# A change to a kernel

A Trainium2 kernel in Tile for eight cores. Each change is traced through the code before it is run; then its result is given, and at the end why.

## The inputs

From the reference program:

~~~python
kernel_name = 'mk_audio_tower_d1_tok_audfeat512_r4_3d3e04'
~~~

The reference program's inputs, by name, type and shape, before any split over the cores:

~~~text
x: bfloat16 [32, 375, 128]
L0_tok_W: bfloat16 [128, 640]
L0_tok_b: bfloat16 [128]
L0_tok_gamma: bfloat16 [128]
L0_tok_beta: bfloat16 [128]
L0_attn_Wqkv: bfloat16 [128, 384]
L0_attn_bqkv: bfloat16 [384]
L0_attn_Wout: bfloat16 [128, 128]
L0_attn_bout: bfloat16 [128]
L0_attn_ln_gamma: bfloat16 [128]
L0_attn_ln_beta: bfloat16 [128]
L0_attn_decay_logits: bfloat16 [8]
L0_ffn_gate_w: bfloat16 [8, 128]
L0_ffn_w1: bfloat16 [8, 128, 128]
L0_ffn_b1: bfloat16 [8, 128]
L0_ffn_w2: bfloat16 [8, 128, 128]
L0_ffn_b2: bfloat16 [8, 128]
L0_ffn_sw1: bfloat16 [128, 128]
L0_ffn_sb1: bfloat16 [128]
L0_ffn_sw2: bfloat16 [128, 128]
L0_ffn_sb2: bfloat16 [128]
~~~

## The kernel

This version passes the check below. Parts that the changes do not touch are left out, as marked.

~~~python
import random
from concourse import mybir
import concourse.bass as bass
from concourse.libnrt import PhysicalAddress, get_dma_mask_from_physical, logical_to_physical_core_id
F32 = mybir.dt.float32
BF = mybir.dt.bfloat16
AF = mybir.ActivationFunctionType
OP = mybir.AluOpType
AX = mybir.AxisListType
ET = mybir.EngineType
NB = 4
T = 371
TP = 384
EPS = 1e-5
def input_shard_spec():
    return {"x": (("core_a", "core_b", "hbm"), None, None)}
class Graph:
    NBANK = 7
    TICK = 3413.0
    def __init__(self):
        self.ops = []
        self.writers = {}
        self.readers = {}
        self.psrefs = {}
        self.bank = {}
    def op(self, eng, dur, fn, r=(), w=(), ps=(), lat=0, bias=0, alt=(), cols=None, after=()):
        i = len(self.ops)
        deps = set(after)
        for s in tuple(r) + tuple(ps):
            deps.update(self.writers.get(s, ()))
        for s in tuple(w):
            deps.update(self.writers.get(s, ()))
            deps.update(self.readers.get(s, ()))
        for s in r:
            self.readers.setdefault(s, set()).add(i)
        for s in tuple(w) + (tuple(ps) if eng == "PE" else ()):
            self.writers.setdefault(s, set()).add(i)
        for s in ps:
            self.psrefs.setdefault(s, set()).add(i)
        ch = [(eng, dur, fn)] + list(alt)
        self.ops.append(dict(ch=ch, deps=sorted(deps), ps=tuple(ps), lat=lat, bias=bias, after=after,
                             cols=dur * 1.2 if cols is None else cols))
        return i
    @staticmethod
    def hop(a, b):
        if a == b:
            return 0 if a == "PE" else 130
        if a == "PE":
            return 200
        if b == "PE":
            return 175
        return 150
    def schedule(self, gain, win, seed=0, jitter=0.0):
        rng = random.Random(seed)
        n = len(self.ops)
        succ = [[] for _ in range(n)]
        for i, o in enumerate(self.ops):
            for d in o["deps"]:
                succ[d].append(i)
        cp = [0.0] * n
        for i in range(n - 1, -1, -1):
            o = self.ops[i]
            cp[i] = o["ch"][0][1] * (0.6 if o["ch"][0][0] == "PE" else 1.0) + max(
                [(o["lat"] or self.hop(o["ch"][0][0], self.ops[s]["ch"][0][0])) + cp[s] for s in succ[i]], default=0)
        pri = [cp[i] + gain * self.ops[i]["bias"] + rng.uniform(-jitter, jitter) for i in range(n)]
        left = [len(o["deps"]) for o in self.ops]
# ... lines 67 to 75 left out
        while ready:
# ... lines 77 to 123 left out
            free[eng] = end
            done[i] = (end, eng, o["lat"])
            for s in o["ps"]:
                psleft[s] -= 1
                if not psleft[s]:
                    banks[held.pop(s)] = end + (175 if eng != "PE" else 0)
            ready.discard(i)
            order.append((t, i, c, fill))
            for s in succ[i]:
                left[s] -= 1
                if not left[s]:
                    ready.add(s)
        assert len(order) == n
        return max(d[0] for d in done), order, bankof
    def emit(self, trials, filler):
        best = None
        for tr in trials:
            res = self.schedule(*tr)
            if best is None or res[0] < best[0]:
                best = res
        self.bank = best[2]
        for t, i, c, fill in best[1]:
            for _ in range(fill):
                filler()
            self.ops[i]["ch"][c][2]()
        return best[0]
def kernel(tc, ins, outs):
    nc = tc.nc
    out = outs[0]
    V, S, G, P = nc.vector, nc.scalar, nc.gpsimd, nc.tensor
    x = ins["x"]
    g = Graph()
    op = g.op
    with (
        tc.sbuf_pool(name="const", bufs=1) as cp,
        tc.psum_pool(name="ps", bufs=1) as pp,
        tc.tile_pool(name="dr", bufs=1, space=bass.MemoryType.DRAM) as dr,
    ):
        S.preload_act_table_set("natural_log_exp_and_others")
        banks = [pp.tile([128, 512], F32, name=f"bank{k}") for k in range(8)]
        fz = cp.tile([128, 256], BF, name="fz")
        def ps(sym, p, shape, dt=F32):
            ap = banks[g.bank[sym]][:]
            if dt is BF:
                ap = ap.bitcast(BF)
            n = 1
            for d in shape:
                n *= d
            ap = ap[0:p, 0:n]
            if len(shape) == 2:
                ap = ap.rearrange("p (a b) -> p a b", b=shape[1])
            elif len(shape) == 3:
                ap = ap.rearrange("p (a b c) -> p a b c", b=shape[1], c=shape[2])
            return ap
        def sb(name, shape, dt=BF):
            return cp.tile(shape, dt, name=name)
        def row(name):
            return ins[name][:].rearrange("(o c) -> o c", o=1)
        x_sb = sb("x_sb", [125, NB, 3, 128])
        wt_raw = sb("wt_raw", [128, 640])
        vecA = sb("vecA", [3, 128])
        vecs = sb("vecs", [32, 128])
        wqkv_raw = sb("wqkv_raw", [128, 384])
        wout_raw = sb("wout_raw", [128, 128])
        bvrow = sb("bvrow", [1, 128])
        gam3 = sb("gam3", [3, 128])
        dec_bc = sb("dec_bc", [128, 8])
        w1 = sb("w1", [128, 9, 128])
        w2 = sb("w2", [128, 9, 128])
        b2 = sb("b2", [9, 128])
        ident = sb("ident", [128, 128])
        ones_row = sb("ones_row", [1, 128])
        ocol = sb("ocol", [128, 1])
        mask01 = sb("mask01", [128, 128])
        cmat = sb("cmat", [128, 128])
        bmask = sb("bmask", [128, 8, 17])
        emask = sb("emask", [128, 2], F32)
        sel = sb("sel", [3, 3, 128])
        selg = sb("selg", [3, 3, 128])
        sel9 = sb("sel9", [9, 8, 128])
        tix = sb("tix", [128, 3, 8], F32)
        lbase = sb("lbase", [128, 8], F32)
        lnb = sb("lnb", [128, 8], F32)
        lt0 = sb("lt0", [128, 3, 8], F32)
        LT = sb("LT", [128, 3, 8], F32)
        epst = sb("epst", [128, 3, 8], F32)
        LTb = sb("LTb", [128, 3, 8, 16])
        WT = sb("WT", [128, 5, 128])
        colA = sb("colA", [128, 4], F32)
        cols = sb("cols", [128, 32], F32)
        colk = sb("colk", [128, 1], F32)
        r = sb("r", [128, NB, TP])
        bst = sb("bst", [128, NB, 6], F32)
        xT = sb("xT", [128, NB, 375])
        mv = sb("mv", [128, 2], F32)
        wq = sb("wq", [128, 384])
        rs_ = sb("rs_", [128, 1], F32)
        wz = sb("wz", [128, 128])
# ... lines 222 to 231 left out
        xi = []
        def dma(q, eng, o, i, r=(), w=(), lat=2200, bias=0):
            k = op(q, 400, lambda: eng.dma_start(out=o, in_=i), r=r, w=w, lat=lat, bias=bias,
                   after=() if bias or q != "SP" else tuple(xi))
            if bias and q == "SP":
                xi.append(k)
        with tc.collective(replica_groups=[list(range(8))], shared_outs=[allst[:], land[:]], sems=1 + NB) as cc:
            for b in range(0, NB, 2):
                dma("SP", nc.sync, x_sb[:, b:b + 2], xv[:, b:b + 2], w=[f"x{b}", f"x{b + 1}"], bias=99)
            dma("ACT", S, wt_raw[:], ins["L0_tok_W"][:, :], w=["wt"], lat=2500, bias=99)
            dma("ACT", S, vecA[0:1, :], row("L0_tok_b"), w=["vecA0"])
            dma("SP", nc.sync, vecA[1:2, :], row("L0_tok_gamma"), w=["vecA1"])
            dma("SP", nc.sync, vecA[2:3, :], row("L0_tok_beta"), w=["vecA2"])
            op("DVE", 80, lambda: V.memset(vecs[:], 0.0), w=["vecs"])
            VS = []
            def vload(a, b, src):
                VS.append(f"vecs{a}")
                dma("SP", nc.sync, vecs[a:b, :], src, r=["vecs"], w=[f"vecs{a}"])
            vload(3, 5, ins["L0_attn_bqkv"][0:256].rearrange("(o c) -> o c", o=2))
            vload(23, 24, row("L0_attn_ln_beta"))
            dma("SP", nc.sync, wqkv_raw[:], ins["L0_attn_Wqkv"][:, :], w=["wqkvr"])
            vload(22, 23, row("L0_attn_bout"))
            vload(14, 22, ins["L0_ffn_gate_w"][:, :])
            dma("SP", nc.sync, bvrow[:], ins["L0_attn_bqkv"][256:384].rearrange("(o c) -> o c", o=1), w=["bvrow"])
            dma("SP", nc.sync, wout_raw[:], ins["L0_attn_Wout"][:, :], w=["woutr"])
            vload(5, 6, row("L0_ffn_sb1"))
            vload(6, 14, ins["L0_ffn_b1"][:, :])
            dma("SP", nc.sync, w1[:, 0:8], ins["L0_ffn_w1"][:, :, :].rearrange("e h f -> h e f"), w=["w1"], lat=4000)
            dma("SP", nc.sync, w1[:, 8], ins["L0_ffn_sw1"][:, :], w=["w1s"])
            dma("SP", nc.sync, w2[:, 0:8], ins["L0_ffn_w2"][:, :, :].rearrange("e f h -> f e h"), w=["w2"], lat=4000)
            dma("SP", nc.sync, w2[:, 8], ins["L0_ffn_sw2"][:, :], w=["w2s"])
            dma("SP", nc.sync, b2[0:8, :], ins["L0_ffn_b2"][:, :], w=["b2"])
            dma("SP", nc.sync, b2[8:9, :], row("L0_ffn_sb2"), w=["b2s"])
            def mk_ident():
                G.memset(ident[:], 1.0)
                G.affine_select(out=ident[:], in_=ident[:], compare_op=OP.is_equal, fill=0.0, base=0,
                                pattern=[[1, 128]], channel_multiplier=-1)
            op("POOL", 400, mk_ident, w=["ident"])
            op("POOL", 600, lambda: G.dma_start(out=dec_bc[:], in_=ins["L0_attn_decay_logits"][:].partition_broadcast(128)),
               w=["dec"], lat=2500)
            op("POOL", 600, lambda: G.dma_start(out=gam3[:], in_=ins["L0_attn_ln_gamma"][:].partition_broadcast(3)),
               w=["gam3"], lat=2500)
            op("DVE", 80, lambda: V.memset(r[:, :, T:TP], 0.0), w=["rpad"])
            op("DVE", 150, lambda: V.memset(ones_row[:], 1.0), w=["ones_row"])
            op("DVE", 20, lambda: V.memset(ocol[:], 1.0 / 128), w=["ocol"])
            op("DVE", 20, lambda: V.memset(epsc[:], EPS), w=["epsc"])
            def mk_mask():
                G.memset(mask01[:], 1.0)
                G.affine_select(out=mask01[:], in_=mask01[:], compare_op=OP.is_ge, fill=0.0, base=0,
                                pattern=[[1, 128]], channel_multiplier=-1)
            op("POOL", 400, mk_mask, w=["mask01"])
            def mk_bmask():
                G.memset(bmask[:], 1.0)
                G.affine_select(out=bmask[:], in_=bmask[:], compare_op=OP.is_ge, fill=0.0, base=0,
                                pattern=[[-16, 8], [0, 17]], channel_multiplier=1)
                G.affine_select(out=bmask[:], in_=bmask[:], compare_op=OP.is_ge, fill=0.0, base=15,
                                pattern=[[16, 8], [0, 17]], channel_multiplier=-1)
            op("POOL", 750, mk_bmask, w=["bmask"])
            def mk_emask():
                for w in range(2):
                    V.tensor_reduce(out=emask[:, w:w + 1], in_=bmask[:, w:8:2, 0:1].rearrange("p h o -> p o h"),
                                    op=OP.add, axis=AX.X)
            op("DVE", 150, mk_emask, r=["bmask", "bst0"], w=["emask"])
            op("DVE", 110, lambda: V.tensor_scalar(cmat[:], ident[:], -1.0 / 128, None, OP.add), r=["ident"], w=["cmat"])
            op("DVE", 470, lambda: V.tensor_copy(sel[:], ident[0:3, 0:3].unsqueeze(2).to_broadcast([3, 3, 128])),
               r=["ident", "bst0"], w=["sel"])
            op("POOL", 2000, lambda: G.tensor_copy(sel9[:], ident[0:9, 0:8].unsqueeze(2).to_broadcast([9, 8, 128])),
               r=["ident", "allst"], w=["sel9"])
            op("DVE", 280, lambda: V.tensor_tensor(selg[:], sel[:], gam3[:].unsqueeze(1).to_broadcast([3, 3, 128]), OP.mult),
               r=["sel", "gam3"], w=["selg"])
            op("POOL", 110, lambda: G.iota(tix[:], pattern=[[128, 3], [0, 8]], base=0, channel_multiplier=1,
                                           allow_small_or_imprecise_dtypes=True), w=["tix"])
            op("ACT", 100, lambda: S.activation(lbase[:], dec_bc[:], AF.Exp, scale=-1.0), r=["dec", "bst0"], w=["lbase"])
            op("ACT", 100, lambda: S.activation(lnb[:], lbase[:], AF.Ln, bias=1.0), r=["lbase"], w=["lnb"])
            op("DVE", 100, lambda: V.tensor_tensor(lt0[:], tix[:], lnb[:].unsqueeze(1).to_broadcast([128, 3, 8]), OP.mult),
               r=["tix", "lnb"], w=["lt0"])
            op("ACT", 110, lambda: S.activation(LT[:], lt0[:], AF.Exp), r=["lt0"], w=["LT"])
            op("DVE", 85, lambda: V.tensor_scalar(epst[:], LT[:], 4.0 * EPS, None, OP.mult), r=["LT"], w=["epst"])
            op("DVE", 280, lambda: V.tensor_copy(LTb[:], LT[:].unsqueeze(3).to_broadcast([128, 3, 8, 16])),
               r=["LT"], w=["LTb"])
            def t_w():
                pw = ps("pw", 128, [5, 128], BF)
                for i in range(5):
                    P.transpose(pw[:, i, :], wt_raw[:, i * 128:(i + 1) * 128], ident[:])
            op("PE", 540, t_w, r=["wt", "ident"], ps=["pw"], bias=20)
            op("DVE", 400, lambda: V.tensor_copy(WT[:], ps("pw", 128, [5, 128], BF)), ps=["pw"], w=["WT"], bias=20)
            op("PE", 30, lambda: P.transpose(ps("pva", 128, [4], BF)[:, 0:3], vecA[:], ident[0:3, 0:3]),
               r=["vecA0", "vecA1", "vecA2", "ident"], ps=["pva"])
            op("DVE", 80, lambda: V.tensor_copy(colA[:, 0:3], ps("pva", 128, [4], BF)[:, 0:3]), ps=["pva"], w=["colA"])
            op("PE", 30, lambda: P.transpose(ps("pv", 128, [32], BF), vecs[:], ident[0:32, 0:32]),
               r=VS + ["ident", "r1"], ps=["pv"])
            op("DVE", 100, lambda: V.tensor_copy(cols[:], ps("pv", 128, [32], BF)), ps=["pv"], w=["cols"])
            op("DVE", 70, lambda: V.tensor_scalar(colk[:], cols[:, 3:4], 1.0, None, OP.add), r=["cols"], w=["colk"])
            op("PE", 160, lambda: P.matmul(ps("pq", 128, [384]), cmat[:], wqkv_raw[:], start=True, stop=True),
               r=["cmat", "wqkvr", "r2"], ps=["pq"])
            op("ACT", 371, lambda: S.copy(wq[:], ps("pq", 128, [384])), ps=["pq"], w=["wq"], alt=[("DVE", 465, lambda: V.tensor_copy(wq[:], ps("pq", 128, [384])))])
            def mk_wz():
                V.tensor_reduce(out=rs_[:], in_=wout_raw[:], op=OP.add, axis=AX.X)
                V.tensor_scalar(rs_[:], rs_[:], 1.0 / 128, None, OP.mult)
                V.tensor_scalar(wz[:], wout_raw[:], rs_[:, 0:1], None, OP.subtract)
            op("DVE", 550, mk_wz, r=["woutr", "bst1"], w=["wz"])
            op("DVE", 80, lambda: V.tensor_copy(colb[:, 0:9], cols[:, 14:23]), r=["cols"], w=["colb"])
            op("PE", 30, lambda: P.matmul(ps("pgc", 128, [9]), cmat[:], colb[:, 0:9], start=True, stop=True),
               r=["cmat", "colb"], ps=["pgc"])
            def cp_g():
                V.tensor_copy(gateT[:], ps("pgc", 128, [9])[:, 0:8])
                V.tensor_copy(boc[:], ps("pgc", 128, [9])[:, 8:9])
            op("DVE", 150, cp_g, ps=["pgc"], w=["gateT", "boc"])
            for e in range(0, 9, 3):
                def mm_w1(e=e):
                    P.matmul(ps(f"pw1{e}", 128, [384]), cmat[:], w1[:, e:e + 3, :].rearrange("p e f -> p (e f)"),
                             start=True, stop=True)
                op("PE", 160, mm_w1, r=["w1", "w1s", "cmat", "r3"], ps=[f"pw1{e}"])
                op("ACT", 371, lambda e=e: S.copy(w1c[:, e:e + 3, :].rearrange("p e f -> p (e f)"), ps(f"pw1{e}", 128, [384])),
                   ps=[f"pw1{e}"], w=[f"w1c{e}"], alt=[("DVE", 465, lambda e=e: V.tensor_copy(
                       w1c[:, e:e + 3, :].rearrange("p e f -> p (e f)"), ps(f"pw1{e}", 128, [384])))])
            for b in range(NB):
                def t_x(b=b):
                    px = ps(f"px{b}", 128, [3, 128], BF)
                    for j in range(3):
                        P.transpose(px[:, j, 0:125], x_sb[:, b, j, :], ident[0:125, 0:125])
                op("PE", 320, t_x, r=[f"x{b}", "ident"], ps=[f"px{b}"], bias=20)
                def c_x(b=b):
                    o = xT[:, b, :].rearrange("f (p j) -> f p j", j=3)
                    i = ps(f"px{b}", 128, [3, 128], BF)[:, :, 0:125].rearrange("f j p -> f p j")
                    return o, i
                op("ACT", 363, lambda c_x=c_x: S.copy(*c_x()), alt=[("DVE", 455, lambda c_x=c_x: V.tensor_copy(*c_x()))], ps=[f"px{b}"], w=[f"xT{b}"], bias=20)
                def m_x(b=b):
                    ph = ps(f"ph{b}", 128, [T])
                    for i in range(5):
                        P.matmul(ph, WT[:, i, :], xT[:, b, i:i + T], start=(i == 0), stop=(i == 4))
# ... lines 363 to 366 left out
            def xchg():
                cc.remote_dma_broadcast_einops(allst[:], bst[:].rearrange("p b f -> p (b f)"), remote_sem=cc.sems[0],
                                               repeat="R p f -> S p R f")
                cc.wait_inc(cc.sems[0], 16, acquire=[allst[:]])
# ... lines 371 to 373 left out
            op("ACT", 100, lambda: S.activation(gv[:, 2:3], gv[:, 3:4], AF.Exp, scale=-0.5), r=["gv3"], w=["gv2"], bias=20)
            op("DVE", 70, lambda: V.tensor_scalar(gv[:, 1:2], mv[:, 0:1], -1.0, None, OP.mult), r=["mv"], w=["gv1"], bias=20)
            op("DVE", 70, lambda: V.tensor_tensor(ad[:, 0:1], gv[:, 2:3], colA[:, 1:2], OP.mult), r=["gv2", "colA"], w=["ad0"], bias=20)
            op("DVE", 70, lambda: V.scalar_tensor_tensor(ad[:, 1:2], ad[:, 0:1], gv[:, 1:2], colA[:, 2:3], OP.mult, OP.add),
               r=["ad0", "gv1", "colA"], w=["ad"], bias=20)
            op("DVE", 70, lambda: V.tensor_tensor(ad[:, 2:3], ad[:, 1:2], cols[:, 23:24], OP.add), r=["ad", "cols"], w=["ad2"])
            def batch(b):
                bi = NB - 1 - b
                N = lambda s: f"{s}.{b}"
                def t(name, shape, dt=BF):
                    return cp.tile(shape, dt, name=f"{name}_{b}")
                def o(eng, dur, fn, r=(), w=(), ps_=(), lat=0, alt=(), cols=None):
                    glob = {"ad", "cols", "colA", "colk", "ident", "ocol", "sel", "selg", "wq", "LT", "LTb", "epst", "bvrow",
                            "ones_row", "emask", "mask01", "bmask", "wz", "boc", "gateT", "w1c0", "w1c3", "w1c6", "w2", "w2s",
                            "b2", "b2s", "rpad", "ad0", "ad2", "r0", "sel9"}
                    f_ = lambda L: [s if s in glob else N(s) for s in L]
                    op(eng, dur, fn, r=f_(r), w=f_(w), ps=f_(ps_), lat=lat, bias=bi, alt=alt, cols=cols)
                def rstd_ops(src, n, p, name, srcsym):
                    lnv = t(name + "l", [p, n], F32)
                    rr = t(name, [p, n])
                    o("ACT", 96, lambda: S.activation(lnv[:], src, AF.Ln), r=[srcsym], w=[name + "l"])
                    o("ACT", 96, lambda: S.activation(rr[:], lnv[:], AF.Exp, scale=-0.5), r=[name + "l"], w=[name])
                    return rr
                def bcast_ops(rr, rsym, p, sl, slsym, name):
                    rT = t(name + "T", [3, p])
                    o("PE", 60, lambda: P.transpose(ps(N(name + "t"), 3, [p], BF), rr[:], ident[0:p, 0:p]),
                      r=[rsym, "ident"], ps_=[name + "t"])
                    o("DVE", 131, lambda: V.tensor_copy(rT[:], ps(N(name + "t"), 3, [p], BF)), ps_=[name + "t"], w=[name + "T"])
                    def f():
                        prs = ps(N(name), 128, [3, p])
                        for j in range(3):
                            P.matmul(prs[:, j, :], sl[:, j, :], rT[:], start=True, stop=True)
                    o("PE", 280, f, r=[name + "T", slsym], ps_=[name])
                    return lambda: ps(N(name), 128, [3 * p])
                def meanvar_ops(src, srcq, w, name, s1, s2):
                    ss = t(name + "s", [w, 3], F32)
                    ve = t(name + "v", [w, 3], F32)
                    def f():
                        pst = ps(N(name), w, [3, 2])
                        for j in range(3):
                            P.matmul(pst[:, j, 0:1], src[:, j * w:(j + 1) * w], ocol[:], start=True, stop=True)
                            P.matmul(pst[:, j, 1:2], srcq[:, j * w:(j + 1) * w], ocol[:], start=True, stop=True)
                    o("PE", 180, f, r=[s1, s2, "ocol"], ps_=[name], cols=6)
                    o("ACT", 75, lambda: S.activation(ss[:], ps(N(name), w, [3, 2])[:, :, 0], AF.Square), ps_=[name], w=[name + "s"])
                    o("DVE", 75, lambda: V.scalar_tensor_tensor(ve[:], ps(N(name), w, [3, 2])[:, :, 1], EPS, ss[:], OP.add, OP.subtract),
                      r=[name + "s"], ps_=[name], w=[name + "v"])
                    return ve[:]
                h = t("h", [128, TP])
                hr = t("hr", [128, 372])
                hq = t("hq", [128, TP])
                xh = t("xh", [128, TP])
                big1 = t("big1", [128, 9 * 372])
                E2 = big1[:, 0:2 * TP].rearrange("p (w t) -> p w t", w=2)
# ... lines 427 to 434 left out
                A = big2[:].rearrange("p (i j w t) -> p i j w t", j=3, i=4, w=2)
                hc = big2[:, 0:8 * 372].rearrange("p (e t) -> p e t", e=8)
                vp = t("vp", [128, 3, 8, 17])
                o("DVE", 85, lambda: V.tensor_copy(vp[:, :, :, 16], LT[:]), r=["LT"], w=["vp1"])
                o("DVE", 290, lambda: V.tensor_scalar(h[:], r[:, b, :], ad[:, 0:1], ad[:, 1:2], OP.mult, OP.add),
                  r=["ad", "ad0", "r", "rpad"], w=["h"],
                  alt=[("ACT", 510, lambda: S.activation(h[:], r[:, b, :], AF.Identity, scale=ad[:, 0:1], bias=ad[:, 1:2]))])
                o("DVE", 270, lambda: V.tensor_tensor(hq[:], h[:], h[:], OP.mult), r=["h"], w=["hq"],
                  alt=[("ACT", 415, lambda: S.activation(hq[:], h[:], AF.Square))])
                ve = meanvar_ops(h, hq, 128, "l1", "h", "hq")
                rs1 = rstd_ops(ve, 3, 128, "rs1", "l1v")
                prs = bcast_ops(rs1, "rs1", 128, sel, "sel", "b1")
                o("DVE", 470, lambda: V.tensor_tensor(xh[:], prs(), h[:], OP.mult), r=["h"], ps_=["b1"], w=["xh"])
                for w in (1, 0):
                    pn = f"pqk{w}"
                    o("PE", 320, lambda w=w, pn=pn: P.matmul(ps(N(pn), 128, [TP]), wq[:, w * 128:(w + 1) * 128], xh[:],
                                                            start=True, stop=True), r=["xh", "wq"], ps_=[pn])
                    o("ACT", 464, lambda w=w, pn=pn: S.activation(E2[:, w, :], ps(N(pn), 128, [TP]), AF.Exp,
                                                                  bias=cols[:, 3 + w:4 + w]), r=["cols"], ps_=[pn], w=[f"E{w}"])
                    o("DVE", 170, lambda w=w: V.tensor_scalar(Em[:, w, :], E2[:, w, :], 1.0, None, OP.min),
                      r=[f"E{w}"], w=[f"Em{w}"])
                    if w == 1:
                        o("ACT", 464, lambda w=w, pn=pn: S.activation(Rk, ps(N(pn), 128, [TP]), AF.Relu,
                                                                      bias=cols[:, 3 + w:4 + w]), r=["cols"], ps_=[pn], w=["Rk"])
                        o("POOL", 864, lambda: G.tensor_tensor(f[:, 1, :], Em[:, 1, :], Rk, OP.add), r=["Em1", "Rk"], w=["f1"],
                          alt=[("DVE", 270, lambda: V.tensor_tensor(f[:, 1, :], Em[:, 1, :], Rk, OP.add))])
                    else:
                        o("DVE", 530, lambda w=w, pn=pn: V.scalar_tensor_tensor(f[:, 0, :], ps(N(pn), 128, [TP]), colk[:, 0:1],
                                                                               Em[:, 0, :], OP.add, OP.max),
                          r=["Em0", "colk"], ps_=[pn], w=["f0"])
                def mm_v():
                    pvv = ps(N("pvv"), 128, [3, 128])
                    for j in range(3):
                        P.matmul(pvv[:, j, :], xh[:, j * 128:(j + 1) * 128], wq[:, 256:384], start=True, stop=False)
                        P.matmul(pvv[:, j, :], ones_row[:], bvrow[:], start=False, stop=True)
                o("PE", 900, mm_v, r=["xh", "wq", "ones_row", "bvrow"], ps_=["pvv"])
                o("DVE", 470, lambda: V.tensor_tensor(vp[:, :, :, 0:16],
                                                      ps(N("pvv"), 128, [3, 128]).rearrange("p j (h f) -> p j h f", f=16),
                                                      LTb[:], OP.mult), r=["LTb"], ps_=["pvv"], w=["vp"])
                for w in range(2):
                    o("DVE", 229, lambda w=w: V.tensor_scalar(qm[:, w, :], f[:, 0, :], emask[:, w:w + 1], None, OP.mult),
                      r=["f0", "emask"], w=[f"qm{w}"])
                def t_k():
                    pkt = ps(N("pkt"), 128, [2, 128], BF)
                    for j in range(2):
                        P.transpose(pkt[:, j, :], f[:, 1, j * 128:(j + 1) * 128], ident[:])
                o("PE", 214, t_k, r=["f1", "ident"], ps_=["pkt"])
                o("ACT", 264, lambda: S.copy(kt[:], ps(N("pkt"), 128, [2, 128], BF)), ps_=["pkt"], w=["kt"],
                  alt=[("DVE", 330, lambda: V.tensor_copy(kt[:], ps(N("pkt"), 128, [2, 128], BF)))])
                def mm_s():
                    pS = ps(N("pS"), 128, [2, 136])
                    v0 = vp[:, 0].rearrange("p h f -> p (h f)")
                    v1 = vp[:, 1].rearrange("p h f -> p (h f)")
                    P.matmul(pS[:, 0, :], kt[:, 0, :], v0, start=True, stop=True)
                    P.matmul(pS[:, 1, :], kt[:, 0, :], v0, start=True, stop=False)
                    P.matmul(pS[:, 1, :], kt[:, 1, :], v1, start=False, stop=True)
                o("PE", 330, mm_s, r=["kt", "vp", "vp1"], ps_=["pS"])
                o("DVE", 350, lambda: V.tensor_tensor(Sb[:], ps(N("pS"), 128, [2, 136]),
                                                      bmask[:].rearrange("p h f -> p (h f)").unsqueeze(1).to_broadcast([128, 2, 136]),
                                                      OP.mult), r=["bmask"], ps_=["pS"], w=["Sb"])
                for i, js in ((0, (0, 1)), (2, (0, 1)), (1, (0, 1)), (3, (0, 1)), (0, (2,)), (2, (2,)), (1, (2,)), (3, (2,))):
                    nj = len(js)
                    pn = f"pA{i}{js[0]}"
                    def mm_a(i=i, js=js, nj=nj, pn=pn):
                        pA = ps(N(pn), 128, [nj, 2, 128])
                        for k, j in enumerate(js):
                            P.matmul(pA[:, k], f[32 * i:32 * i + 32, 1, j * 128:(j + 1) * 128],
                                     qm[32 * i:32 * i + 32, :, j * 128:(j + 1) * 128], start=True, stop=True,
                                     tile_position=(32 * i, 0))
                    o("PE", 215 * nj, mm_a, r=["f1", "qm0", "qm1"], ps_=[pn])
                    mk = mask01[:].unsqueeze(1).to_broadcast([128, 2 * nj, 128])
                    Ao = A[:, i, js[0]:js[0] + nj].rearrange("p j w t -> p (j w) t")
                    An = [f"A{j}{i}" for j in js]
                    if i < 2:
                        o("DVE", 65 + 267 * nj, lambda Ao=Ao, pn=pn, mk=mk, nj=nj: V.tensor_tensor(
                            Ao, ps(N(pn), 128, [2 * nj, 128]), mk, OP.mult), r=["mask01"], ps_=[pn], w=An)
                    else:
                        at = t(f"at{i}{js[0]}", [128, 2 * nj, 128])
                        o("ACT", 51 + 214 * nj, lambda at=at, pn=pn, nj=nj: S.copy(at[:], ps(N(pn), 128, [2 * nj, 128])),
                          ps_=[pn], w=["at" + pn])
                        o("POOL", 90 + 530 * nj, lambda at=at, Ao=Ao, mk=mk: G.tensor_tensor(Ao, at[:], mk, OP.mult),
                          r=["mask01", "at" + pn], w=An,
                          alt=[("DVE", 65 + 135 * nj, lambda at=at, Ao=Ao, mk=mk: V.tensor_tensor(Ao, at[:], mk, OP.mult))])
                for j in range(3):
                    def mm_o(j=j):
                        po = ps(N("po"), 128, [24, 17]).rearrange("p (j h) f -> p j h f", h=8)
                        if j:
                            P.matmul(po[:, j].rearrange("p h f -> p (h f)"), f[:, 0, j * 128:(j + 1) * 128], Sb[:, j - 1, :],
                                     start=True, stop=False, skip_group_check=True)
                        for hd in range(8):
                            P.matmul(po[:, j, hd, :], A[:, hd // 2, j, hd % 2, :], vp[:, j, hd, :],
                                     start=(j == 0), stop=True, skip_group_check=True)
# ... lines 527 to 531 left out
                o("DVE", 95, lambda: V.tensor_tensor(den[:], pov()[:, :, :, 16], epst[:], OP.add), r=["epst"], ps_=["po"], w=["den"])
                o("DVE", 220, lambda: V.reciprocal(rec[:], den[:]), r=["den"], w=["rec"])
                o("DVE", 470, lambda: V.tensor_tensor(on[:], pov()[:, :, :, 0:16], rec[:].unsqueeze(3).to_broadcast([128, 3, 8, 16]),
                                                      OP.mult), r=["rec"], ps_=["po"], w=["on"])
                oT = t("oT", [128, TP])
                def t_o():
                    pot = ps(N("pot"), 128, [3, 128], BF)
                    for j in range(3):
                        P.transpose(pot[:, j, :], on[:, j].rearrange("p h f -> p (h f)"), ident[:])
                o("PE", 320, t_o, r=["on", "ident"], ps_=["pot"])
                o("ACT", 371, lambda: S.copy(oT[:], ps(N("pot"), 128, [3 * 128], BF)), ps_=["pot"], w=["oT"],
                  alt=[("DVE", 465, lambda: V.tensor_copy(oT[:], ps(N("pot"), 128, [3 * 128], BF)))])
                zs = t("zs", [128, 372])
                zq = t("zq", [128, 372])
                o("PE", 310, lambda: P.matmul(ps(N("pzz"), 128, [372]), wz[:], oT[:, 0:372], start=True, stop=True),
                  r=["wz", "oT"], ps_=["pzz"])
                o("ACT", 454, lambda: S.activation(zs[:], ps(N("pzz"), 128, [372]), AF.Identity, bias=boc[:, 0:1]),
                  r=["boc"], ps_=["pzz"], w=["zs"],
                  alt=[("DVE", 520, lambda: V.tensor_scalar(zs[:], ps(N("pzz"), 128, [372]), boc[:, 0:1], None, OP.add))])
                o("DVE", 263, lambda: V.tensor_tensor(zq[:], zs[:], zs[:], OP.mult), r=["zs"], w=["zq"],
                  alt=[("ACT", 405, lambda: S.activation(zq[:], zs[:], AF.Square))])
                def mm_zv():
                    pzv = ps(N("pzv"), 124, [3])
                    for j in range(3):
                        P.matmul(pzv[:, j:j + 1], zq[:, j * 124:(j + 1) * 124], ocol[:], start=True, stop=True)
                o("PE", 90, mm_zv, r=["zq", "ocol"], ps_=["pzv"])
                zv = t("zv", [124, 3], F32)
                o("DVE", 75, lambda: V.tensor_scalar(zv[:], ps(N("pzv"), 124, [3]), EPS, None, OP.add), ps_=["pzv"], w=["zv"])
# ... lines 560 to 564 left out
                o("DVE", 286, lambda: V.tensor_scalar(hr[:], r[:, b, 0:372], ad[:, 0:1], ad[:, 2:3], OP.mult, OP.add),
                  r=["ad2", "ad0", "r", "rpad"], w=["hr"])
                o("DVE", 460, lambda: V.tensor_tensor(t1[:], prz(), zs[:], OP.mult), r=["zs"], ps_=["b2c"], w=["t1"])
                o("DVE", 263, lambda: V.tensor_tensor(h2[:], t1[:], hr[:], OP.add), r=["t1", "hr"], w=["h2"])
                o("DVE", 263, lambda: V.tensor_tensor(h2q[:], h2[:], h2[:], OP.mult), r=["h2"], w=["h2q"],
                  alt=[("ACT", 405, lambda: S.activation(h2q[:], h2[:], AF.Square))])
                ve2 = meanvar_ops(h2, h2q, 124, "l2", "h2", "h2q")
                r2 = rstd_ops(ve2, 3, 124, "r2", "l2v")
                pr2 = bcast_ops(r2, "r2", 124, sel, "sel", "b3")
                x2 = t("x2", [128, 372])
                o("DVE", 460, lambda: V.tensor_tensor(x2[:], pr2(), h2[:], OP.mult), r=["h2"], ps_=["b3"], w=["x2"])
                def mm_g():
                    pg = ps(N("pg"), 124, [3, 8])
                    for j in range(3):
                        P.matmul(pg[:, j, :], x2[:, j * 124:(j + 1) * 124], gateT[:], start=True, stop=True)
                o("PE", 90, mm_g, r=["x2", "gateT"], ps_=["pg"])
                m8 = t("m8", [124, 3, 8], F32)
                dl = t("dl", [124, 3, 8], F32)
                ge = t("ge", [124, 3, 8], F32)
                ex = t("ex", [124, 3, 8], F32)
                em = t("em", [124, 3, 8], F32)
                zz = t("zz", [124, 2, 3], F32)
                dn = t("dn", [124, 3], F32)
                rd = t("rd", [124, 3], F32)
                cw = t("cw", [124, 3, 9])
                cT = t("cT", [9, 372])
                C = t("C", [128, 8, 372])
                cdr = dr.tile([8, 372], BF, name=f"cdr_{b}")
                o("DVE", 35, lambda: V.memset(cw[:], 1.0), r=["r"], w=["cw"])
                pgv = lambda: ps(N("pg"), 124, [3, 8])
                for j in range(3):
                    o("DVE", 73, lambda j=j: V.max(out=m8[:, j, :], in_=pgv()[:, j, :]), ps_=["pg"], w=[f"m8{j}"])
                ms = ["m80", "m81", "m82"]
                o("DVE", 94, lambda: V.tensor_tensor(dl[:], pgv(), m8[:, :, 0:1].to_broadcast([124, 3, 8]), OP.subtract),
                  r=ms, ps_=["pg"], w=["dl"])
                o("ACT", 113, lambda: S.activation(ex[:], dl[:], AF.Exp), r=["dl"], w=["ex"])
                o("DVE", 94, lambda: V.tensor_tensor(ge[:], pgv(), m8[:, :, 1:2].to_broadcast([124, 3, 8]), OP.is_ge),
                  r=ms, ps_=["pg"], w=["ge"])
                o("DVE", 94, lambda: V.tensor_tensor(em[:], ge[:], ex[:], OP.mult), r=["ge", "ex"], w=["em"])
                o("DVE", 94, lambda: V.tensor_reduce(out=zz[:, 0], in_=ex[:], op=OP.add, axis=AX.X), r=["ex"], w=["zz0"])
                o("DVE", 94, lambda: V.tensor_reduce(out=zz[:, 1], in_=em[:], op=OP.add, axis=AX.X), r=["em"], w=["zz1"])
                o("DVE", 72, lambda: V.scalar_tensor_tensor(dn[:], zz[:, 0], 1e-20, zz[:, 1], OP.mult, OP.add), r=["zz0", "zz1"], w=["dn"])
                o("DVE", 88, lambda: V.reciprocal(rd[:], dn[:]), r=["dn"], w=["rd"])
                o("DVE", 94, lambda: V.tensor_tensor(cw[:, :, 0:8], em[:], rd[:].unsqueeze(2).to_broadcast([124, 3, 8]), OP.mult),
                  r=["em", "rd"], w=["cw"])
                def t_c():
                    pct = ps(N("pct"), 9, [3, 124], BF)
                    for j in range(3):
                        P.transpose(pct[:, j, :], cw[:, j, :], ident[0:124, 0:124])
                o("PE", 320, t_c, r=["cw", "ident"], ps_=["pct"])
                o("ACT", 361, lambda: S.copy(cT[:], ps(N("pct"), 9, [372], BF)), ps_=["pct"], w=["cT"],
                  alt=[("DVE", 455, lambda: V.tensor_copy(cT[:], ps(N("pct"), 9, [372], BF)))])
                if b != NB - 1:
                    o("SP", 600, lambda: nc.sync.dma_start(out=cdr[:], in_=cT[0:8, :]), r=["cT"], w=["cdr"], lat=1900)
                    for hf in range(2):
                        o("SP", 600, lambda hf=hf: nc.sync.dma_start(
                            out=C[:, 4 * hf:4 * hf + 4].rearrange("p e t -> p (e t)"),
                            in_=cdr[4 * hf:4 * hf + 4].rearrange("e t -> (e t)").partition_broadcast(128)),
                          r=["cdr"], w=[f"C{hf}"], lat=2600 + 700 * hf)
                for e in (8, 0, 1, 2, 3, 4, 5, 6, 7):
                    pn = f"pz{e}"
                    o("PE", 310, lambda e=e, pn=pn: P.matmul(ps(N(pn), 128, [372]), w1c[:, e, :], x2[:], start=True, stop=True),
                      r=["x2", "w1c0", "w1c3", "w1c6"], ps_=[pn])
                    o("ACT", 454, lambda e=e, pn=pn: S.activation(h1[:, e, :], ps(N(pn), 128, [372]), AF.Relu,
                                                                  bias=cols[:, 6 + e:7 + e] if e < 8 else cols[:, 5:6]),
                      r=["cols"], ps_=[pn], w=[f"h1{e}"],
                      alt=[("DVE", 520, lambda e=e, pn=pn: V.tensor_scalar(h1[:, e, :], ps(N(pn), 128, [372]),
                                                                           cols[:, 6 + e:7 + e] if e < 8 else cols[:, 5:6], 0.0,
                                                                           OP.add, OP.max))])
                if b != NB - 1:
                    for e in range(0, 8, 2):
                        hcf = lambda en, e=e: en.tensor_tensor(hc[:, e:e + 2, :], h1[:, e:e + 2, :], C[:, e:e + 2, :], OP.mult)
                        o("DVE", 456, lambda hcf=hcf: hcf(V), r=[f"h1{e}", f"h1{e + 1}", f"C{e // 4}"], w=[f"hc{e}"],
                          alt=[("POOL", 1545, lambda hcf=hcf: hcf(G))])
                else:
                    for e in range(8):
                        pn = f"pC{e}"
                        o("PE", 310, lambda e=e, pn=pn: P.matmul(ps(N(pn), 128, [372]), sel9[:, e, :], cT[:], start=True, stop=True),
                          r=["cT", "sel9"], ps_=[pn], cols=26)
                        o("DVE", 455, lambda e=e, pn=pn: V.tensor_tensor(hc[:, e, :], ps(N(pn), 128, [372]), h1[:, e, :], OP.mult),
                          r=[f"h1{e}"], ps_=[pn], w=[f"hc{e}"])
                tv = lambda ap: ap.rearrange("p (t j) -> p j t", j=3)
                def py1():
                    py = ps(N("py"), 124, [3, 128])
                    for j in range(3):
                        P.matmul(py[:, j, :], tv(h2[:])[:, j, :], ident[:], start=(j == 0), stop=False, skip_group_check=True)
                        P.matmul(py[:, j, :], tv(h1[:, 8, :])[:, j, :], w2[:, 8, :], start=False, stop=False, skip_group_check=True)
                        P.matmul(py[:, j, :], tv(cT[:])[:, j, :], b2[:], start=False, stop=False, skip_group_check=True)
                o("PE", 960, py1, r=["h2", "h18", "cT", "ident", "w2", "w2s", "b2", "b2s"], ps_=["py"])
                for e in range(8):
                    def py2(e=e):
                        py = ps(N("py"), 124, [3, 128])
                        for j in range(3):
                            P.matmul(py[:, j, :], tv(hc[:, e, :])[:, j, :], w2[:, e, :], start=False,
                                     stop=(e == 7), skip_group_check=True)
                    o("PE", 320, py2, r=[f"hc{e // 2 * 2}" if b != NB - 1 else f"hc{e}", "w2"], ps_=["py"])
                ob = land[:, b, 0]
                o("ACT", 371, lambda: S.copy(ob, ps(N("py"), 124, [3, 128])), ps_=["py"], w=["ob"])
                o("POOL", 250, lambda: send(b, ob), r=["ob"], w=["sent"], lat=5000)
            def send(b, ob):
                for arm in tc.SwitchCoreId([ET.Pool], n=128):
                    me = arm.logical % 8
                    lg0 = arm.logical - me
                    dst = logical_to_physical_core_id(lg0, arm.node_id_4, trn_type="TRN2")
                    if me != 0:
                        pa = PhysicalAddress.from_phys(dst, node_id=arm.node_id_4)
                        cc.remote_dma(land[:, b, me], ob, remote_sem=cc.sems[1 + b], pid=pa.pnc, routing_id=pa.rid,
                                      dma_engine_mask=get_dma_mask_from_physical(arm.pa.phys, dst))
            def recv(b):
                ov = out[:, :, :].rearrange("(r b) t c -> b t r c", b=NB)[b]
                for arm in tc.SwitchCoreId([ET.Pool, ET.SP], n=128):
                    me = arm.logical % 8
                    lg0 = arm.logical - me
                    if me == 0:
                        dst = logical_to_physical_core_id(lg0, arm.node_id_4, trn_type="TRN2")
                        n = 0
                        for q in range(1, 8):
                            src = logical_to_physical_core_id(lg0 + q, arm.node_id_4, trn_type="TRN2")
                            n += bin(get_dma_mask_from_physical(src, dst)).count("1")
                        om = ov[0:369].rearrange("(p j) r c -> p r j c", j=3)
                        ot = ov[369:371].rearrange("(p j) r c -> p r j c", j=2)
                        cc.wait_inc(cc.sems[1 + b], n, acquire=[land[:, b]])
                        nc.sync.dma_start(out=om, in_=land[0:123, b])
                        nc.sync.dma_start(out=ot, in_=land[123:124, b, :, 0:2])
            V.memset(fz[:], 0.0)
            filler = lambda: P.matmul(banks[7][:, 0:256], fz[:, 0:128], fz[:], start=True, stop=True)
            for b in range(NB):
                g.op("PE", 0, lambda: None, r=[f"r{b}"], w=[f"r.{b}"])
                batch(b)
            for b in range(NB):
                op("SP", 1200, lambda b=b: recv(b), r=[f"sent.{b}"] + [f"C1.{k}" for k in range(NB - 1)], w=[f"done.{b}"], bias=-9)
            for _ in range(10):
                filler()
            trials = [(4000, 60)]
            pred = g.emit(trials, filler)
~~~

## The check

Each version is built for the chip and then run in the instruction-level simulator with its race detector on. The run must end, and the outputs must be finite and agree with the reference within bounds. A version can fail by a data race, a semaphore race, a deadlock, NaN or inf, wrong values, a read of memory that it has not written, or a refusal by the build. The simulator fills memory that was never written with NaN and refuses most reads of bytes that still belong to an earlier tile. Tile gives a tile its slot at its first write; tiles of one tag take their slots in the order in which the code first writes them, while other ready work may be reordered; a deadlock over slots is found when the kernel is built.

## Change 1, to the kernel above

~~~diff
--- before.py
+++ after.py
@@ -190,7 +190,7 @@
         dec_bc = sb("dec_bc", [128, 8])
         w1 = sb("w1", [128, 9, 128])
         w2 = sb("w2", [128, 9, 128])
-        b2 = sb("b2", [9, 128])
+        b2 = sb("b2", [128, 128])
         ident = sb("ident", [128, 128])
         ones_row = sb("ones_row", [1, 128])
         ocol = sb("ocol", [128, 1])
@@ -200,7 +200,7 @@
         emask = sb("emask", [128, 2], F32)
         sel = sb("sel", [3, 3, 128])
         selg = sb("selg", [3, 3, 128])
-        sel9 = sb("sel9", [9, 8, 128])
+        sel9 = sb("sel9", [128, 8, 128])
         tix = sb("tix", [128, 3, 8], F32)
         lbase = sb("lbase", [128, 8], F32)
         lnb = sb("lnb", [128, 8], F32)
@@ -260,8 +260,8 @@
             dma("SP", nc.sync, w1[:, 8], ins["L0_ffn_sw1"][:, :], w=["w1s"])
             dma("SP", nc.sync, w2[:, 0:8], ins["L0_ffn_w2"][:, :, :].rearrange("e f h -> f e h"), w=["w2"], lat=4000)
             dma("SP", nc.sync, w2[:, 8], ins["L0_ffn_sw2"][:, :], w=["w2s"])
-            dma("SP", nc.sync, b2[0:8, :], ins["L0_ffn_b2"][:, :], w=["b2"])
-            dma("SP", nc.sync, b2[8:9, :], row("L0_ffn_sb2"), w=["b2s"])
+            dma("SP", nc.sync, b2[0:8, :], ins["L0_ffn_b2"][:, :], r=["b2z"], w=["b2"])
+            dma("SP", nc.sync, b2[8:9, :], row("L0_ffn_sb2"), r=["b2z"], w=["b2s"])
             def mk_ident():
                 G.memset(ident[:], 1.0)
                 G.affine_select(out=ident[:], in_=ident[:], compare_op=OP.is_equal, fill=0.0, base=0,
@@ -295,7 +295,7 @@
             op("DVE", 110, lambda: V.tensor_scalar(cmat[:], ident[:], -1.0 / 128, None, OP.add), r=["ident"], w=["cmat"])
             op("DVE", 470, lambda: V.tensor_copy(sel[:], ident[0:3, 0:3].unsqueeze(2).to_broadcast([3, 3, 128])),
                r=["ident", "bst0"], w=["sel"])
-            op("POOL", 2000, lambda: G.tensor_copy(sel9[:], ident[0:9, 0:8].unsqueeze(2).to_broadcast([9, 8, 128])),
+            op("POOL", 2000, lambda: G.tensor_copy(sel9[:], ident[:, 0:8].unsqueeze(2).to_broadcast([128, 8, 128])),
                r=["ident", "allst"], w=["sel9"])
             op("DVE", 280, lambda: V.tensor_tensor(selg[:], sel[:], gam3[:].unsqueeze(1).to_broadcast([3, 3, 128]), OP.mult),
                r=["sel", "gam3"], w=["selg"])
@@ -467,7 +467,7 @@
                     for j in range(3):
                         P.matmul(pvv[:, j, :], xh[:, j * 128:(j + 1) * 128], wq[:, 256:384], start=True, stop=False)
                         P.matmul(pvv[:, j, :], ones_row[:], bvrow[:], start=False, stop=True)
-                o("PE", 900, mm_v, r=["xh", "wq", "ones_row", "bvrow"], ps_=["pvv"])
+                o("PE", 660, mm_v, r=["xh", "wq", "ones_row", "bvrow"], ps_=["pvv"])
                 o("DVE", 470, lambda: V.tensor_tensor(vp[:, :, :, 0:16],
                                                       ps(N("pvv"), 128, [3, 128]).rearrange("p j (h f) -> p j h f", f=16),
                                                       LTb[:], OP.mult), r=["LTb"], ps_=["pvv"], w=["vp"])
@@ -501,7 +501,7 @@
                             P.matmul(pA[:, k], f[32 * i:32 * i + 32, 1, j * 128:(j + 1) * 128],
                                      qm[32 * i:32 * i + 32, :, j * 128:(j + 1) * 128], start=True, stop=True,
                                      tile_position=(32 * i, 0))
-                    o("PE", 215 * nj, mm_a, r=["f1", "qm0", "qm1"], ps_=[pn])
+                    o("PE", 215 * nj, mm_a, r=["f1", "qm0", "qm1"], ps_=[pn], cols=64 * nj)
                     mk = mask01[:].unsqueeze(1).to_broadcast([128, 2 * nj, 128])
                     Ao = A[:, i, js[0]:js[0] + nj].rearrange("p j w t -> p (j w) t")
                     An = [f"A{j}{i}" for j in js]
@@ -587,7 +587,8 @@
                 dn = t("dn", [124, 3], F32)
                 rd = t("rd", [124, 3], F32)
                 cw = t("cw", [124, 3, 9])
-                cT = t("cT", [9, 372])
+                cT = t("cT", [128, 372])
+                o("POOL", 400, lambda: G.memset(cT[:], 0.0), w=["cT"])
                 C = t("C", [128, 8, 372])
                 cdr = dr.tile([8, 372], BF, name=f"cdr_{b}")
                 o("DVE", 35, lambda: V.memset(cw[:], 1.0), r=["r"], w=["cw"])
@@ -612,8 +613,8 @@
                     for j in range(3):
                         P.transpose(pct[:, j, :], cw[:, j, :], ident[0:124, 0:124])
                 o("PE", 320, t_c, r=["cw", "ident"], ps_=["pct"])
-                o("ACT", 361, lambda: S.copy(cT[:], ps(N("pct"), 9, [372], BF)), ps_=["pct"], w=["cT"],
-                  alt=[("DVE", 455, lambda: V.tensor_copy(cT[:], ps(N("pct"), 9, [372], BF)))])
+                o("ACT", 361, lambda: S.copy(cT[0:9], ps(N("pct"), 9, [372], BF)), ps_=["pct"], w=["cT"],
+                  alt=[("DVE", 455, lambda: V.tensor_copy(cT[0:9], ps(N("pct"), 9, [372], BF)))])
                 if b != NB - 1:
                     o("SP", 600, lambda: nc.sync.dma_start(out=cdr[:], in_=cT[0:8, :]), r=["cT"], w=["cdr"], lat=1900)
                     for hf in range(2):
@@ -640,7 +641,7 @@
                     for e in range(8):
                         pn = f"pC{e}"
                         o("PE", 310, lambda e=e, pn=pn: P.matmul(ps(N(pn), 128, [372]), sel9[:, e, :], cT[:], start=True, stop=True),
-                          r=["cT", "sel9"], ps_=[pn], cols=26)
+                          r=["cT", "sel9"], ps_=[pn])
                         o("DVE", 455, lambda e=e, pn=pn: V.tensor_tensor(hc[:, e, :], ps(N(pn), 128, [372]), h1[:, e, :], OP.mult),
                           r=[f"h1{e}"], ps_=[pn], w=[f"hc{e}"])
                 tv = lambda ap: ap.rearrange("p (t j) -> p j t", j=3)
~~~

### Trace

1. The hunks in order.
   - `b2` grows from `[9, 128]` to `[128, 128]` in the `const` pool.
   - `sel9` grows from `[9, 8, 128]` to `[128, 8, 128]`.
   - The two loads of `b2` gain `r=["b2z"]`. Their targets stay `b2[0:8, :]` and `b2[8:9, :]`.
   - The Pool copy that fills `sel9` reads `ident[:, 0:8]`, broadcast to `[128, 8, 128]`.
   - `mm_v` has its modelled duration cut from 900 to 660.
   - `mm_a` gains `cols=64 * nj`.
   - `cT` grows from `[9, 372]` to `[128, 372]`, and a Pool memset to 0.0 is added with `w=["cT"]`.
   - The copy out of PSUM goes to `cT[0:9]`, in both the ACT form and the DVE alternative.
   - The `pC{e}` matmul loses `cols=26`.
   - No semaphore, pool tag or PSUM shape is altered.

2. Space. `b2` takes 256 bytes per partition before and after. `sel9` takes 2048 and `cT` takes 744. Only the number of partitions grows, and a tile of fewer partitions already reserves its bytes on all 128. The sum is unchanged.

3. The hints. `dur` and `cols` are stored in the op record; `cols` defaults to `dur * 1.2`. For `mm_a` with `nj=2`, cols goes from 516 to 128. For `pC{e}` it goes from 26 to 372. For `mm_v` it goes from 1080 to 792. These can move the issue order, the fillers and the bank assignment. The body of `schedule` is partly left out, so the new order cannot be derived. The printed part keeps `left[s]` counts, so an op becomes ready only after all of its `deps`, and Tile adds the semaphores for the traced accesses. No printed line makes a value depend on these numbers.

4. `sel9`. Is every row written and right? `mk_ident` writes all of `ident[:]`, 128 by 128, with ones where partition equals column. `ident[:, 0:8]` is `[128, 8]`; `unsqueeze(2).to_broadcast([128, 8, 128])` matches `sel9[:]`. Row p, block e holds 1 when p = e. Rows 8 to 127 hold 0 in every block. The op reads `ident` and `allst`, as before. The operand is bf16 in SBUF on Pool, with no PSUM involved. All 128 rows come out finite.

5. `cT`. Is the memset ordered before the copy, and could it wipe the copied rows?
   - The memset goes through `o`, and `cT` is not in `glob`, so its name is `cT.b`, for example `cT.0`.
   - It is created before the copy. The copy has `w=["cT"]`, so `deps.update(self.writers.get(s, ()))` gives it the memset as a dependency.
   - `emit` therefore issues the memset first, and Tile turns the overlap on rows 0 to 8 into a wait from Pool to ACT or DVE.
   - The memset covers rows 0 to 127 and the copy overwrites rows 0 to 8. Rows 9 to 127 stay 0.0.
   - The store to `cdr` reads `cT[0:8, :]` with `r=["cT"]`, after both writers.
   
   The destination `cT[0:9]` is `[9, 372]`, and the source `ps(N("pct"), 9, [372], BF)` is `[9, 372]`. This closes for b = 0, 1, 2 and 3 alike, since each batch has its own name `cT_{b}`.

6. The `pC{e}` matmul, b = 3 only. The stationary operand `sel9[:, e, :]` is `[128, 128]` and the moving operand `cT[:]` is `[128, 372]`. Contraction is over 128 rows on both sides. At e = 0 only row 0 contributes; at e = 7 only row 7. Rows 9 to 127 give 0 times 0. The output is 372 fp32 columns, within one bank of 512. The values are as before.

7. `py1`. It runs `P.matmul(py[:, j, :], tv(cT[:])[:, j, :], b2[:], start=False, stop=False, ...)` for j = 0, 1, 2. `tv(cT[:])[:, j, :]` is now `[128, 124]` and `b2[:]` is `[128, 128]`. The shapes agree, and the contraction covers 128 partitions instead of 9. `cT` is clean by step 5. Who writes `b2` rows 9 to 127?

8. The writers of `b2`. The printed writes are `dma("SP", nc.sync, b2[0:8, :], ins["L0_ffn_b2"][:, :], r=["b2z"], w=["b2"])` and `dma("SP", nc.sync, b2[8:9, :], row("L0_ffn_sb2"), r=["b2z"], w=["b2s"])`. Together they cover rows 0 to 8. Both name `b2z` as read, which points to an intended zeroing op.
   - No hunk adds an op with `w=["b2z"]`, and no printed line has one.
   - The left-out lines are stated to be untouched by the change. In the version before, `b2` had only nine rows, all of them loaded, so those lines cannot address rows 9 to 127.
   
   Finding: rows 9 to 127 of `b2` have no writer.

9. Does the missing name stop anything at build time? In `Graph.op`, `for s in tuple(r) + tuple(ps): deps.update(self.writers.get(s, ()))` yields an empty set for `b2z`. The line `self.readers.setdefault(s, set()).add(i)` merely records it. No KeyError and no unmet count arise; the loads become ready on their other dependencies. The name is harmless and orders nothing.

10. What the product gives. `const` has `bufs=1` and `b2` is a tile with its own name. The printed code shows no earlier tile in those bytes, so they are never-written memory and hold NaN in the simulator. For each column c, `py[t, c]` adds the sum over p of `cT[p, t] * b2[p, c]`. For p = 0 to 8 the terms are finite. For p = 9 to 127 each term is 0.0 times NaN, which is NaN. The zeros in `cT` do not mask it. The Trainium skill's page on TensorE states that a matmul computes `lhsT.T @ rhs`, so all rows of the contraction enter the sum.

11. How far the NaN goes. `py1` writes all three blocks j, so every element of the `[124, 3, 128]` region is NaN. `py2` runs with `start=False` and accumulates onto it for e = 0 to 7. `S.copy(ob, ps(N("py"), 124, [3, 128]))` moves it into `land[:, b, 0]`, `send` carries it to rank 0's `land`, and `recv` stores it to `out`. It happens in all four batches on every core, on any schedule.

12. Other candidates for an earlier failure. The new memset on Pool has no `deps` (it reads nothing and no earlier op names its `cT`), and every op is issued only after its `deps`, so it closes no cycle among the ops. No semaphore count changes: `sems` stays `1 + NB`, and the waits on 16 and `n` are untouched. The operands of the new instructions are legal by steps 4, 5 and 6. The `b2` tile does have writers (rows 0 to 8), so it is a tile with a slot, not one without any write.

13. Weighing. The certain fault is the unwritten part of `b2` read by `py1`. It can be named as an unwritten read or as NaN. The check says that never-written bytes are filled with NaN, while a refused read is stated for bytes of an earlier tile, which this is not. The forecast is therefore that the matmul yields NaN in `py` and the outputs are not finite. The unwritten-read label is the second choice.

Verdict before the run: it produces NaN or inf (chance of passing: 3 in 100).

### Result

The version read memory that it had not written, or went out of bounds.

~~~text
concourse.bass_interp.WorkerFailure: Worker process crashed during simulation: 1 (exit code 1), 2 (exit code 1), 3 (exit code 1), 4 (exit code 1), 5 (exit code 1), 6 (exit code 1), 7 (exit code 1), 8 (exit code 1)
Worker 1 raised RuntimeError: Attempt to read data for sbuf tensor b2_123 (id: 18) accessed memory that's partially uninitialized
(The other workers' errors are in this exception's `raised`, and on stderr.)
~~~

## Trying a fix

Step 8 already found this fault: `b2` rows 9 to 127 have no writer. The message's `b2_123` is that `[128, 128]` SBUF tile, partially uninitialized because the loads fill rows 0 to 8 only; `py1` reads `b2[:]`. The repair tried here supplies the missing writer of `b2z`, created before both loads.

~~~diff
--- before.py
+++ after.py
@@ -261,4 +261,5 @@
             dma("SP", nc.sync, w2[:, 0:8], ins["L0_ffn_w2"][:, :, :].rearrange("e f h -> f e h"), w=["w2"], lat=4000)
             dma("SP", nc.sync, w2[:, 8], ins["L0_ffn_sw2"][:, :], w=["w2s"])
+            op("DVE", 150, lambda: V.memset(b2[:], 0.0), w=["b2z"])
             dma("SP", nc.sync, b2[0:8, :], ins["L0_ffn_b2"][:, :], r=["b2z"], w=["b2"])
             dma("SP", nc.sync, b2[8:9, :], row("L0_ffn_sb2"), r=["b2z"], w=["b2s"])
~~~

The memset writes all 128 rows, and `b2z` in `writers` puts it before both loads, which then replace rows 0 to 8. Rows 9 to 127 of both operands are zero, so the added terms vanish. The space total and the semaphore counts stay. The op is created before every other op that names `b2z` or touches `b2`, so it has no `deps` and adds no cycle among the ops. The remaining risk is the new issue order from the altered durations and `cols`, whose scheduler body is partly left out, or a second fault hidden by the first. Chance of passing: 88 in 100.

The patched version passed the check.

The run confirms that zeroing all 128 rows of `b2` before both loads is enough for the check, which does not cover a chip, where nothing was run. The patch cures the fault and keeps every part of the change. Both `b2` loads now wait for the DVE memset, as their `r=["b2z"]` asked. The new durations and `cols` values ran only together with the rest, so none is proven alone.

## Why change 1 failed

The rule that decides the case is in the check: a read of memory that the version has not written fails it. Zeros in `cT` rows 9 to 127 do not excuse the read of the matching rows of `b2`. Before the change both operands had nine rows, all written.

On a chip (not run), the matmul would multiply leftover SBUF bytes by zero: finite leftovers add nothing, a NaN or infinity pattern spoils the sum.

The trace in hindsight. The cause was right, the manner of failing was not. Step 8 decided it, with step 9 showing why the unmatched `b2z` passes the build. One argument in step 8 does not follow: "those lines cannot address rows 9 to 127", since an untouched line that writes `b2[:]` would have widened with the tile. The message, not that argument, shows that no such write came before the read.

Step 13 is false in using "a refused read is stated for bytes of an earlier tile, which this is not" to put the unwritten-read label second: the check also lists "a read of memory that it has not written" as a failure, and the simulator stopped at such a read.

Step 11 is false for this run in "It happens in all four batches on every core": all eight workers crashed, and no NaN in `py`, `land` or `out` was reported. The NaN product of step 10 was not reached in worker 1 either, since its read of `b2` was refused.

The counts recompute: 516 to 128, 26 to 372, 1080 to 792; 256, 2048 and 744 bytes. Step 3 left the new issue order open because part of `schedule` is left out; the patched version passed with the new durations and `cols` values in place.

To carry over. When a matmul operand is widened to 128 partitions, check that every added row is written before the first full read, and that each new dependency name has an op that writes it; zeros in the other operand do not make the read legal.
